# A change to a kernel

A Trainium2 kernel in raw Bass. Each change is traced through the code before it is run; then its result is given, and at the end why.

## The inputs

From the reference program:

~~~python
kernel_name = 'mk_seq_postln_d2_jaxref_r4_19a700'
~~~

The reference program's inputs, by name, type and shape:

~~~text
L0_attn_x: float32 [4, 2048, 256]
L0_attn_Wqkvg: float32 [1024, 256]
L0_attn_bqkvg: float32 [1024]
L0_attn_wave_frequency: float32 [16]
L0_attn_wave_damping: float32 [16]
L0_attn_wave_phase: float32 [16]
L0_attn_field_coupling: float32 [16, 16]
L0_attn_Wout: float32 [256, 256]
L0_attn_bout: float32 [256]
L0_ffn_sim_matrix: float32 [256, 16]
L0_ffn_gates: float32 [16]
L0_ffn_q_proj: float32 [16, 256, 64]
L0_ffn_k_proj: float32 [16, 256, 64]
L0_ffn_v_proj: float32 [16, 256, 64]
L0_ffn_o_proj: float32 [16, 64, 256]
L1_attn_W_in: float32 [256, 1024]
L1_attn_conv_w: float32 [512, 1, 4]
L1_attn_conv_b: float32 [512]
L1_attn_W_x: float32 [512, 32]
L1_attn_W_dt: float32 [512, 512]
L1_attn_b_dt: float32 [512]
L1_attn_A_log: float32 [16]
L1_attn_D: float32 [512]
L1_attn_W_out: float32 [512, 256]
L1_ffn_router_indices: int32 [512, 2]
L1_ffn_routing_weights: float32 [512, 8]
L1_ffn_gate_up_proj: float32 [8, 256, 512]
L1_ffn_gate_up_proj_bias: float32 [8, 512]
L1_ffn_down_proj: float32 [8, 256, 256]
L1_ffn_down_proj_bias: float32 [8, 256]
~~~

## The kernel

This version passes the check below. Parts that the changes do not touch are left out, as marked.

~~~python
import math
from contextlib import ExitStack
import concourse.bass as bass
from concourse import mybir
F32 = mybir.dt.float32
F32R = mybir.dt.float32r
BF16 = mybir.dt.bfloat16
I32 = mybir.dt.int32
ALU = mybir.AluOpType
ACT = mybir.ActivationFunctionType
AX = mybir.AxisListType
P = 128
BATCH, SEQ, D = 4, 2048, 256
TILES = SEQ // P
CHUNK = 512
CHUNKS = SEQ // CHUNK
KC = D // P
EPS = 1e-5
HEADS, HD, FIELD = 16, 16, 512
LAST = FIELD - 2
EXPERTS, EHD = 16, 64
QKV = 3 * EHD
INNER, STATE, TAPS = 512, 16, 4
KI = INNER // P
MOE_E, MOE_TOK, MOE_F = 8, 512, 256
LIMIT, ALPHA = 7.0, 1.702
MASKED = -1e30
HALF = SEQ // 2
def build_program(nc, t, out):
# ... lines 30 to 32 left out
    bc_dram = nc.dram_tensor("bc_rows", (2 * STATE, SEQ), F32).ap()
    top = ExitStack()
    with top:
        copies = {}
        def tile(stack, name, shape, dt=F32):
            copies[name] = copies.get(name, 0) + 1
            named = name if copies[name] == 1 else f"{name}_{copies[name]}"
            return stack.enter_context(nc.sbuf_tensor(named, shape, dt))
        sems = {}
        def sem(name):
            if name not in sems:
                sems[name] = nc.alloc_semaphore(name=name)
            return sems[name]
        def clear(names_before):
            numbers = [h.num for n, h in sems.items() if n not in names_before]
            nc.gpsimd.sem_clear(range(min(numbers), max(numbers) + 1))
# ... lines 49 to 51 left out
                nc.release_semaphore(sems.pop(name))
        PS = top.enter_context(nc.psum_tensor("PS", [P, 8 * CHUNK], F32))
        def bank(i, n=1):
            return PS[:, i * CHUNK:(i + n) * CHUNK]
        ident = tile(top, "ident", [P, P])
# ... lines 57 to 63 stand in the diff
            rstd = tile(s, name + "_rstd", [P, tiles])
            var_ready, rstd_ready = sem(name + "_var_ready"), sem(name + "_rstd_ready")
            norm_done, tr_ready = sem(name + "_norm_done"), sem(name + "_tr_ready")
            tr_copied = sem(name + "_tr_copied")
            class Steps:
                done = norm_done
                copied = tr_copied
                @staticmethod
                def statistics(dve, g):
                    dve.drain()
                    for i in range(4 * g, 4 * g + 4):
                        dve.bn_stats(stats[:, i, :], tok[:, i, :])
                    dve.drain()
# ... lines 77 to 94 stand in the diff
                def transpose(pe, g):
                    pe.wait_ge(norm_done, g + 1)
                    for p in (2 * g, 2 * g + 1):
                        if p >= 2:
                            pe.wait_ge(tr_copied, p - 1)
                        for k in range(KC):
                            for j in range(2):
                                o = bank(tr_bank + p % 2)[:, k * 256 + j * P:k * 256 + (j + 1) * P]
                                last = pe.transpose(o, tok[:, 2 * p + j, k * P:(k + 1) * P], ident[:, :])
                        last.then_inc(tr_ready, 1)
                @staticmethod
                def copy(act, g):
                    for p in (2 * g, 2 * g + 1):
                        act.wait_ge(tr_ready, p + 1)
                        act.activation(xT[:, :, 256 * p:256 * p + 256],
                                       bank(tr_bank + p % 2).rearrange("p (k n) -> p k n", k=KC),
                                       ACT.Copy).then_inc(tr_copied, 1)
# ... lines 112 to 123 left out
        layer0(nc, t, out, top, tile, sem, sems, clear, release, bank, ident, ones, half_pow, layer_norm, kpad, x2_dram,
               x2T_dram)
        layer1(nc, t, out, top, tile, sem, sems, clear, bank, ident, ones, layer_norm, x2_dram, x2T_dram,
               bc_dram)
def layer0(nc, t, out, top, tile, sem, sems, clear, release, bank, ident, ones, half_pow, layer_norm, kpad, x2_dram,
           x2T_dram):
    with ExitStack() as L:
# ... lines 131 to 143 left out
        xT = tile(L, "xT", [P, KC, SEQ])
        with ExitStack() as s:
# ... lines 146 to 167 left out
            with nc.Block() as block:
                @block.sync
                def _(sp):
# ... lines 171 to 180 left out
                    sp.dma_start(xT[:, :, :], t["xT"][0].rearrange("(k p) n -> p k n", p=P)).then_inc(big, 16)
# ... lines 182 to 200 left out
                def _(act):
# ... lines 202 to 206 left out
                    act.activation(sm[:, 1:2], sm[:, 0:1], ACT.Exp, scale=-1.0).then_inc(a1, 1)
# ... lines 208 to 210 left out
                    act.activation(decay[:, :], tf[:, :], ACT.Exp, scale=sm[:, 3:4]).then_inc(a1, 1)
# ... lines 212 to 216 left out
                    act.activation(wmoh[0][:, :, :], wmoh_in[:, :, :], ACT.Copy).then_inc(hi_ready, 1)
                    act.activation(wo[0][:, :, :], wo_in[:, :, :], ACT.Copy).then_inc(hi_ready, 1)
                @block.vector
                def _(dve):
# ... lines 221 to 227 left out
                    dve.tensor_scalar(sm[:, 3:4], sm[:, 3:4], -1.0, None, ALU.mult).then_inc(v1, 1)
# ... lines 229 to 304 left out
        tok = tile(L, "tok", [P, TILES, D])
        ss, rs = tile(L, "ss", [P, TILES]), tile(L, "rs", [P, TILES])
        with nc.Fori(0, BATCH) as b:
            with ExitStack() as s:
                wave_branch(nc, t, b, s, tile, sem, bank, ident, tok, xT, wqkvg, bq, bg_half, bout, wout, toep,
                            cct, layer_norm, simn, half_pow, ss, rs)
            with ExitStack() as s:
                head_mixture(nc, t, b, s, tile, sem, bank, ident, half_pow, tok, xT, wmoh, wo, simn, gate_sig, causal,
# ... lines 313 to 316 left out
def wave_branch(nc, t, b, s, tile, sem, bank, ident, tok, xT, wqkvg, bq, bg_half, bout, wout, toep, cct,
# ... lines 318 to 330 left out
    with nc.Block() as block:
        @block.sync
        def _(sp):
            sp.dma_start(tok[:, :, :], t["x"][b].rearrange("(i p) d -> p i d", p=P)).then_inc(sem("tok_in"), 16)
# ... lines 335 to 367 left out
        def _(dve):
# ... lines 369 to 373 left out
            for u, (c, n) in enumerate(units):
# ... lines 375 to 382 left out
                dve.scalar_tensor_tensor(deposit, bank(4 * w + 2), bq[:, 2 * KC + c:2 * KC + c + 1],
                                         qf[:, 1, :], ALU.add, ALU.mult).then_inc(used, 1)
# ... lines 385 to 394 left out
    tr, trc, cv, cvc, fcr = (sem(n) for n in ("dep_tr", "dep_copied", "conv_ready", "conv_copied", "field_ready"))
    wd, mm, su = sem("wave_done"), sem("wout_ready"), sem("wout_used")
# ... lines 397 to 400 left out
    with nc.Block() as block:
        @block.tensor
        def _(pe):
# ... lines 404 to 410 left out
            for sc in range(4):
                for c in range(KC):
                    last = pe.transpose(bank(sc)[:, c * P:(c + 1) * P], conv[:, c, sc * P:(sc + 1) * P], ident[:, :])
                last.then_inc(tr, 1)
            pe.wait_ge(trc, 4)
            for c in range(KC):
                steps = [(0, 0)] + [(e, sc) for sc in range(1, 4) for e in range(2)] + [(1, 0)]
                for q, (e, sc) in enumerate(steps):
                    for j in range(4):
                        h = c * 8 + 2 * j + e
                        last = pe.matmul(bank(4 + c)[32 * j:32 * j + 32, sc * P:FIELD], dpad[:, sc, h, :],
                                         toep[:, h, 0:FIELD - sc * P], start=(q == 0), stop=(q == len(steps) - 1),
                                         tile_position=(0, 32 * j))
# ... lines 424 to 430 left out
            for i in range(TILES):
                pe.wait_ge(wd, i // 4 + 1)
                if i >= 5:
                    pe.wait_ge(su, i - 4)
# ... lines 435 to 437 left out
                last.then_inc(mm, 1)
# ... lines 439 to 445 left out
        def _(act):
            for c in range(KC):
                act.wait_ge(cv, c + 1)
                act.activation(conv[:, c, :], bank(4 + c), ACT.Copy).then_inc(cvc, 1)
            for g in range(TILES // 4):
                act.wait_ge(ln1.done, g + 1)
# ... lines 452 to 470 left out
        def _(dve):
            for sc in range(4):
                dve.wait_ge(tr, sc + 1)
# ... lines 474 to 487 left out
            for g in range(TILES // 4):
                for i in range(4 * g, 4 * g + 4):
                    dve.wait_ge(mm, i + 1)
                    dve.tensor_tensor(tok[:, i, :], tok[:, i, :], bank(i % 5)[:, 0:D], ALU.add).then_inc(su, 1)
# ... lines 492 to 495 left out
def head_mixture(nc, t, b, s, tile, sem, bank, ident, half_pow, tok, xT, wmoh, wo, simn, gate_sig, causal, ident_bf,
# ... lines 497 to 504 left out
    with ExitStack() as g:
# ... lines 506 to 516 left out
        pr, pa, pu, au, qr, qt, qc, ql, hi, lo = (sem(n) for n in (
# ... lines 518 to 523 left out
        with nc.Block() as block:
            @block.gpsimd
            def _(pool):
                pool.memset(v[:, :, EHD:P], 0.0)
                for i in range(TILES):
                    pool.wait_ge(hi, i + 1)
                    if i >= 2:
                        pool.wait_ge(pr, SLABS * (i - 1))
# ... lines 532 to 536 left out
            def _(pe):
# ... lines 538 to 553 left out
                for i in range(TILES):
                    pe.wait_ge(lo, i + 1)
                    for j in range(SLABS):
# ... lines 557 to 566 left out
                        last.then_inc(pr, 1)
# ... lines 568 to 576 left out
            def _(dve):
# ... lines 578 to 588 left out
                def gating(half):
# ... lines 590 to 596 left out
                    dve.tensor_tensor(lg[:, w, :], bank(5 + 2 * half)[:, 0:TILES // 2 * EXPERTS].rearrange("p (i e) -> p i e", e=EXPERTS),
                                      wide(rs[:, w]), ALU.mult).then_inc(lt, 1)
# ... lines 599 to 626 left out
                    dve.tensor_tensor(rw[:, w, :], ex[:, w, :], wide(ss[:, w]), ALU.mult).then_inc(gd, 1)
                gating(0)
                for i in range(TILES):
                    if i == 1:
                        gating(1)
                    for e in range(4, EXPERTS):
                        if e == 4 or expert_slab(e) > expert_slab(e - 1):
                            dve.wait_ge(pr, SLABS * i + expert_slab(e) + 1)
# ... lines 635 to 640 left out
                        done = (e + 1) * QKV // CHUNK - e * QKV // CHUNK
                        if done:
                            op.then_inc(pu, done)
# ... lines 644 to 657 left out
            def _(act):
                def round_x(i):
                    if i >= 2:
                        act.wait_ge(pr, SLABS * (i - 1))
                    act.activation(xhi[:, i % 2, :, :], xT[:, :, i * P:(i + 1) * P], ACT.Copy).then_inc(hi, 1)
                def weigh(i):
# ... lines 664 to 667 left out
                    for e in range(4):
                        if e in (0, 2):
                            act.wait_ge(pr, SLABS * i + expert_slab(e) + 1)
                        act.activation(acc[:, i % 2, e, :], expert(e), ACT.Copy, scale=rw[:, i, e:e + 1]).then_inc(pa, 1)
# ... lines 672 to 692 left out
    with ExitStack() as g:
# ... lines 694 to 697 left out
        scale = 1.0 / math.sqrt(EHD)
        sr, mr, pr, tr, tc, pv, ou = (sem(n) for n in (
# ... lines 700 to 704 left out
        with nc.Block() as block:
# ... lines 706 to 711 left out
            def _(pe):
                def scores(i):
                    tile_q = slice(i * P, (i + 1) * P)
                    for n in range(first[i], first[i + 1]):
                        _, c, keys = chunks[n]
                        if i and c < first[i] - first[i - 1]:
                            pe.wait_ge(pr, first[i - 1] + c + 1)
# ... lines 719 to 738 left out
                for i in range(TILES):
                    if i + 1 < TILES:
                        scores(i + 1)
                    for n in range(first[i], first[i + 1]):
                        _, c, keys = chunks[n]
                        pe.wait_ge(pr, n + 1)
# ... lines 745 to 750 left out
                        last.then_inc(tr, 1)
# ... lines 752 to 755 left out
            def _(dve):
                def maximum(i):
# ... lines 758 to 767 left out
                    dve.tensor_scalar(mneg[:, i:i + 1], top, -scale, None, ALU.mult).then_inc(mr, 1)
                def result(i):
                    dve.wait_ge(pr, first[i + 1])
# ... lines 771 to 778 left out
                for i in range(TILES):
                    if i + 1 < TILES:
                        maximum(i + 1)
                    for n in range(first[i], first[i + 1]):
                        keys = chunks[n][2]
                        dve.wait_ge(tr, n + 1)
# ... lines 785 to 791 left out
            def _(act):
                for i in range(TILES):
                    act.wait_ge(mr, i + 1)
                    for n in range(first[i], first[i + 1]):
                        _, c, keys = chunks[n]
                        act.activation(prob[:, i % 2, c * CHUNK:c * CHUNK + keys], bank(c)[:, 0:keys], ACT.Exp,
                                       bias=mneg[:, i:i + 1], scale=scale, accum_out=den[:, i, c:c + 1])\
                           .then_inc(pr, 1)
    heads.close()
    with ExitStack() as g:
# ... lines 802 to 804 left out
        mr, tr, th, tc, yr, yu, st = (sem(n) for n in (
# ... lines 806 to 808 left out
        with nc.Block() as block:
            @block.sync
            def _(sp):
                for g in range(TILES // 4):
                    rows = slice(4 * g * P, 4 * (g + 1) * P)
                    sp.wait_ge(ln2.done, g + 1)
                    sp.dma_start(x2_dram[b][rows, :].rearrange("(i p) d -> p i d", p=P),
                                 tok[:, 4 * g:4 * g + 4, :]).then_inc(st, 16)
                    sp.wait_ge(ln2.copied, 2 * g + 2)
                    sp.dma_start(x2T_dram[b].rearrange("(k p) n -> p k n", p=P)[:, :, rows],
                                 x2T[:, :, rows]).then_inc(st, 16)
                sp.wait_ge(st, 2 * 16 * TILES // 4)
            @block.gpsimd
            def _(pool):
                for i in range(TILES):
                    if i >= 2:
                        pool.wait_ge(tr, 2 * i - 2)
# ... lines 826 to 833 left out
            def _(pe):
# ... lines 835 to 842 left out
                for i in range(TILES):
# ... lines 844 to 847 left out
                    for h in range(2):
# ... lines 849 to 851 left out
                        last.then_inc(tr, 1)
# ... lines 853 to 860 left out
            def _(dve):
                def add(i):
                    dve.wait_ge(yr, i + 1)
                    dve.tensor_tensor(tok[:, i, :], tok[:, i, :], bank(4 + i % 2)[:, 0:D], ALU.add).then_inc(yu, 1)
# ... lines 865 to 886 left out
            def _(act):
                for i in range(TILES):
                    for h in range(2):
                        act.wait_ge(tr, 2 * i + h + 1)
                        if i >= 2:
                            act.wait_ge(yr, i - 1)
                        act.activation(mix_hi[:, i % 2, 4 * h:4 * h + 4, :],
                                       bank(2 * (i % 2) + h).rearrange("p (k n) -> p k n", k=4),
                                       ACT.Copy).then_inc(th, 1)
# ... lines 896 to 899 left out
def layer1(nc, t, out, top, tile, sem, sems, clear, bank, ident, ones, layer_norm, x2_dram, x2T_dram, bc_dram):
    with ExitStack() as L:
        kept = tile(L, "kept", [P, MOE_TOK // P, D])
        with ExitStack() as W:
# ... lines 904 to 906 left out
            w_x = tile(W, "w_x", [P, KI, 2 * STATE])
# ... lines 908 to 911 left out
            tok = tile(W, "tok1", [P, TILES, D])
            xT = tile(W, "x2T", [P, KC, SEQ])
            w_x_in, w_out, turned0 = shared[:, 0:2, :], shared[:, 2:4, :].rearrange("p a (c d) -> p (a c) d", d=D), shared
            ld, av = sem("l1_loaded"), sem("a_ready")
            first_xT = [sem(f"first_x2T{half}") for half in range(2)]
            with nc.Block() as block:
# ... lines 918 to 932 left out
                def _(act):
# ... lines 934 to 937 left out
                    act.mul(w_x[:, :, STATE:2 * STATE], w_x[:, :, STATE:2 * STATE], 0.5)
                @block.vector
                def _(dve):
                    dve.wait_ge(av, 1)
                    dve.tensor_scalar(a_neg[:, :], a_neg[:, :], -1.0, None, ALU.mult)
                    for m in range(KI):
                        dve.tensor_scalar(skip[:, m, :], ident[:, :], dskip[:, m:m + 1], 0.5, ALU.mult, ALU.mult)
            with ExitStack() as s:
                u = tile(s, "u", [P, KI, SEQ])
                dt = tile(s, "dt", [P, KI, SEQ])
                dtu = tile(s, "dtu", [P, KI, SEQ])
                b_cols = tile(s, "b_cols", [P, TILES, STATE])
                da = tile(s, "da", [P, 2, KI, CHUNK])
                h = tile(s, "h", [P, 2, KI, CHUNK])
                hc = tile(s, "hc", [P, 2, 2, CHUNK])
# ... lines 953 to 965 stand in the diff
                with ExitStack() as g:
                    J = project(g, first_xT, 1)
                    with nc.Block() as block:
                        @block.sync
# ... lines 970 to 985 left out
                with nc.Fori(0, BATCH - 1) as it:
                    with ExitStack() as g:
                        S = scan(g)
                        O = finish(g, BATCH - 1 - it, BATCH - 2 - it, S)
# ... lines 990 to 1018 left out
                with ExitStack() as g:
                    S = scan(g)
                    O = finish(g, 0, None, S)
                    with nc.Block() as block:
                        @block.sync
                        def _(sp):
                            S.sync(sp)
                            O.sync(sp)
                            O.stored(sp)
                        @block.gpsimd
                        def _(pool):
                            S.gpsimd(pool)
                            O.gpsimd(pool)
                        @block.tensor
                        def _(pe):
                            S.tensor(pe, O)
                            O.tensor(pe)
                        @block.scalar
                        def _(act):
                            S.scalar(act, O)
                            O.scalar(act)
                        @block.vector
# ... lines 1041 to 1059 stand in the diff
    bcr, bcc, bt, bk, dr, mn, ln, du, dd, ct = (sem(n) for n in (
        "bc_ready", "bc_copied", "b_turned", "b_cols_kept", "dt_mm", "dt_min", "dt_ln", "dt_used", "dtu_ready",
        "bc_stored"))
    ht, hk, hp, hb, cl = (sem(n) for n in ("head_turned", "head_kept", "head_times_b", "head_b_ready", "head_c_loaded"))
    units = [(half, m) for half in range(2) for m in range(KI)]
    U, AHEAD = 2 * KI, KI + 2
    bc_bank, dt_bank = [0, 2], [2, 0, 2, 0, 2, 0, 2, 0]
    class Steps:
        @staticmethod
# ... lines 1069 to 1082 stand in the diff
        @staticmethod
        def gpsimd(pool):
            if before is not None:
                pool.wait_ge(*before.products)
            pool.memset(xin[:, :, 0:TAPS - 1], 0.0).then_inc(z, 1)
        @staticmethod
        def tensor(pe):
            def in_proj(v):
# ... lines 1091 to 1093 left out
                if m == 0:
                    pe.wait_ge(xT_ready[half], 16 * xT_parts)
                if v == 0 and before is not None:
                    pe.wait_ge(before.w_in_loaded, 16)
                for j in range(2):
                    n = 2 * half + j
                    for k in range(KC):
                        last = pe.matmul(bank(4 + 2 * (v % 2) + j), w_x_in[:, k, m * P:(m + 1) * P],
                                         xT[:, k, n * CHUNK:(n + 1) * CHUNK], start=(k == 0), stop=(k == KC - 1))
                last.then_inc(pr, 1)
            def u_proj(where, rows, weights, half, ready):
                for j in range(2):
                    n = 2 * half + j
                    for k in range(KI):
                        last = pe.matmul(bank(where + j)[0:rows, :], weights(k),
                                         u[:, k, n * CHUNK:(n + 1) * CHUNK], start=(k == 0), stop=(k == KI - 1))
                last.then_inc(ready, 1)
            def bc_proj(half):
                pe.wait_ge(uu, KI * (half + 1))
                if half:
# ... lines 1114 to 1125 stand in the diff
                if v == 1:
                    pe.wait_ge(bk, 1)
                if v >= 2:
                    pe.wait_ge(du, v - 1)
                u_proj(dt_bank[v], P, lambda k: w_dt[:, k, m * P:(m + 1) * P], half, dr)
            def turn_first():
                pe.wait_ge(dd, KI)
                pe.wait_ge(cp, U)
                for c in range(4):
                    for m in range(KI):
                        op = pe.transpose(bank(4 + c)[:, m * P:(m + 1) * P], dtu[:, m, c * P:(c + 1) * P], ident[:, :])
                    op.then_inc(ht, 1)
            def first_to_channels():
                pe.wait_ge(hp, 4)
                for m in range(KI):
                    for c in range(4):
                        op = pe.transpose(bank(4 + m)[:, c * P:(c + 1) * P],
                                          tok[:, 2 * c:2 * c + 2, :].rearrange("p i d -> p (i d)")[:, m * P:(m + 1) * P],
                                          ident[:, :])
                op.then_inc(hb, 1)
            for v in range(AHEAD):
# ... lines 1147 to 1162 left out
        @staticmethod
        def scalar(act):
            def taps_in(v):
                half, m = units[v]
                w, src = v % 3, bank(4 + 2 * (v % 2), 2)
                act.wait_ge(pr, v + 1)
                if v >= 3:
                    act.wait_ge(uu, v - 2)
                act.activation(xc[:, w, :], src, ACT.Identity, bias=cb[:, m:m + 1], scale=cw[:, m, TAPS - 1:TAPS])
                if half == 0:
                    act.activation(halo[:, m, :], src[:, HALF - TAPS + 1:HALF], ACT.Copy)
                else:
                    act.wait_ge(cp, m + 1)
                    act.activation(xin[:, w, 0:TAPS - 1], halo[:, m, :], ACT.Copy)
                act.activation(xin[:, w, TAPS - 1:], src, ACT.Copy).then_inc(cp, 1)
            def tanh(v):
                act.wait_ge(cv, v + 1)
                act.activation(th[:, v % 2, :], xc[:, v % 3, :], ACT.Tanh).then_inc(tr, 1)
# ... lines 1181 to 1193 stand in the diff
                x = dtu[:, m, half * HALF:(half + 1) * HALF]
                act.wait_ge(mn, v + 1)
                act.activation(x, x, ACT.Exp).then_inc(ln, 1)
                act.wait_ge(ln, 2 * v + 1)
                act.activation(x, x, ACT.Ln, bias=1.0).then_inc(ln, 1)
            def keep_first(c):
                act.wait_ge(ht, c + 1)
                act.activation(turned0[:, c, :], bank(4 + c), ACT.Copy).then_inc(hk, 1)
            def first_decay():
                act.wait_ge(uu, U)
                act.wait_ge(du, KI)
                act.activation(da[:, 0, :, :], dt[:, :, 0:CHUNK], ACT.Exp, scale=a_neg[:, 0:1])
            def first_times_b(n):
                if n == 0:
                    act.wait_ge(hk, 4)
                    if before is not None:
                        before.stored(act)
                for c in range(4):
                    act.activation(tok[:, 8 * n + 2 * c:8 * n + 2 * c + 2, :].rearrange("p i d -> p (i d)"), turned0[:, c, :],
                                   ACT.Copy, scale=b_cols[:, c, n:n + 1]).then_inc(hp, 1)
            taps_in(0)
            for v in range(1, AHEAD):
# ... lines 1216 to 1239 left out
        def vector(dve):
            def conv(v):
                m, w = units[v][1], v % 3
                dve.wait_ge(cp, v + 1)
                for j in range(TAPS - 1):
                    op = dve.scalar_tensor_tensor(xc[:, w, :], xin[:, w, j:j + HALF], cw[:, m, j:j + 1],
                                                  xc[:, w, :], ALU.mult, ALU.add)
# ... lines 1247 to 1249 left out
            def silu(v):
                half, m = units[v]
                dve.wait_ge(tr, v + 1)
                dve.scalar_tensor_tensor(u[:, m, half * HALF:(half + 1) * HALF], th[:, v % 2, :], 1.0,
                                         xc[:, v % 3, :], ALU.add, ALU.mult).then_inc(uu, 1)
            def clip(v):
                half, m = units[v]
                dve.wait_ge(dr, v + 1)
                dve.tensor_scalar(dtu[:, m, half * HALF:(half + 1) * HALF], bank(dt_bank[v], 2), bdt[:, m:m + 1],
                                  40.0, ALU.add, ALU.min).then_inc(mn, 1)
            def softplus(v):
                half, m = units[v]
                at = slice(half * HALF, (half + 1) * HALF)
                dve.wait_ge(ln, 2 * v + 2)
                dve.scalar_tensor_tensor(dt[:, m, at], bank(dt_bank[v], 2), bdt[:, m:m + 1], dtu[:, m, at],
                                         ALU.add, ALU.max).then_inc(du, 1)
                dve.drain()
                dve.tensor_tensor(dtu[:, m, at], dt[:, m, at], u[:, m, at], ALU.mult).then_inc(dd, 1)
# ... lines 1268 to 1298 stand in the diff
    bt_at = [tok[:, 8 * w:8 * w + 8, :].rearrange("p (c i) d -> p c (i d)", c=4) for w in range(2)]
    hc_at = [hc[:, 0, :, :], hc[:, 1, :, :], kept[:, :, :].rearrange("p (m i) d -> p m (i d)", m=2)]
    steps = [(q, n) for q in range(QUARTERS) for n in range(N)]
    S = len(steps)
    fills = [("turn", 0, c) for c in range(4)]
    for s_, (q, n) in enumerate(steps):
# ... lines 1305 to 1313 left out
    def span(q):
        return slice(q * CHUNK, (q + 1) * CHUNK)
    def fill_bank(x):
        return bank(BS + number[x] % 4)
    class Steps:
# ... lines 1319 to 1321 left out
        def tensor(pe, after):
# ... lines 1323 to 1351 left out
            def gather(s_, j):
# ... lines 1353 to 1362 left out
                if j == 1:
                    c, m = n // 4, n % 4
                    at = q * CHUNK + c * P
                    op = pe.matmul(bank(Y + c)[:, m * P:(m + 1) * P], u[:, m, at:at + P], skip[:, m, :],
                                   start=False, stop=(n == N - 1), skip_group_check=True)
                op.then_inc(yr, 1)
            done = number["b", 1, 0]
            for s_ in range(S):
                for m in range(KI):
                    while s_ + 1 < S and done <= number["b", s_ + 1, m]:
                        fill(fills[done])
                        done += 1
                    if s_ and m % 2:
                        gather(s_ - 1, m // 2)
            after.z_proj(pe, 0)
            gather(S - 1, 0)
            gather(S - 1, 1)
            after.z_proj(pe, 1)
        @staticmethod
        def sync(sp):
            for s_, (q, n) in enumerate(steps):
# ... lines 1384 to 1389 stand in the diff
        def scalar(act, after):
            def keep_turned(q, c):
                x = ("turn", q, c)
                act.wait_ge(xt, 4 * (q - 1) + c + 1)
                act.activation(turned(q)[:, c, :], fill_bank(x), ACT.Copy).then_inc(xd, 1)
            def times_b(s_, c):
# ... lines 1396 to 1401 left out
                act.activation(bt_at[s_ % 2][:, c, :], turned(q)[:, c, :], ACT.Copy,
                               scale=b_cols[:, 4 * q + c, n:n + 1]).then_inc(pd, 1)
            def decay(s_):
# ... lines 1405 to 1407 left out
                act.activation(da[:, s_ % 2, :, :], dt[:, :, span(q)], ACT.Exp, scale=a_neg[:, n:n + 1]).then_inc(dr, 1)
            def save(s_):
                q, n = steps[s_]
                if q + 1 < QUARTERS:
                    act.wait_ge(sd, KI * (s_ + 1))
                    act.activation(state[:, n, :], h[:, s_ % 2, :, CHUNK - 1], ACT.Copy).then_inc(sv, 1)
            def keep_y(q):
                act.wait_ge(yr, 2 * N * (q + 1))
                for c in range(4):
                    act.activation(turned(q)[:, c, :], bank(Y + c), ACT.Copy).then_inc(yd, 1)
# ... lines 1418 to 1430 left out
            after.z_tanh(act, 0)
            keep_y(QUARTERS - 1)
        @staticmethod
        def gpsimd(pool):
# ... lines 1435 to 1440 stand in the diff
                    if p >= 3:
                        pool.wait_ge(yr, p - 2)
                    pool.tensor_tensor(hc_at[p % 3], h[:, s_ % 2, 2 * j:2 * j + 2, :],
                                       c_sb[:, s_ % 3, :].unsqueeze(1).broadcast_to([P, 2, CHUNK]), ALU.mult)\
                        .then_inc(hr, 1)
        @staticmethod
        def vector(dve):
            for s_, (q, n) in enumerate(steps):
                for m in range(KI):
# ... lines 1450 to 1454 left out
                    if m == 0 and 2 <= s_:
                        dve.wait_ge(sv, min(s_ - 1, (QUARTERS - 1) * N))
                    first = state[:, n, m:m + 1] if q else 0.0
                    dve.tensor_tensor_scan(h[:, s_ % 2, m, :], da[:, s_ % 2, m, :],
                                           fill_bank(("b", s_, m)), first, ALU.mult, ALU.add).then_inc(sd, 1)
    return Steps
def output(nc, b, ahead, g, tile, sem, bank, ident, tok, xT, w_z, w_x_in, w_out, w_in_dram, w_out_dram, dt, dtu, turned0,
           x2_dram, x2T_dram, kept, layer_norm, out, scanned):
    def turned(q):
        return turned_at(turned0, dtu, q)
    th = dtu[:, :, (CHUNKS - 1) * CHUNK:CHUNKS * CHUNK].rearrange("p (w j) n -> p w j n", w=2)
    xT_in = [sem(f"next_x2T{half}") for half in range(2)]
    pr, tr, yt, zu, mm, su, kp, st = (sem(n) for n in ("z_proj", "z_tanh", "y_turned", "z_used", "out_mm",
                                                       "out_used", "tokens_kept", "out_stored"))
# ... lines 1469 to 1476 stand in the diff
        added = su
        xT_ready = xT_in
        w_in_loaded = w_in_in
        products = scanned.products
        @staticmethod
        def z_proj(pe, u):
# ... lines 1483 to 1485 left out
            if u >= 2:
                pe.wait_ge(zu, u - 1)
            for j in range(2):
                m = 2 * h + j
                for k in range(KC):
                    last = pe.matmul(bank(Z + 2 * (u % 2) + j), w_z[:, k, m * P:(m + 1) * P],
                                     xT[:, k, n * CHUNK:(n + 1) * CHUNK], start=(k == 0), stop=(k == KC - 1))
            last.then_inc(pr, 1)
        @staticmethod
        def tensor(pe):
            def project(n):
# ... lines 1497 to 1499 left out
                pe.wait_ge(zu, 2 * n + 2)
                for i in range(4 * n, 4 * n + 4):
                    if i >= 2:
                        pe.wait_ge(su, i - 1)
                    for k in range(KI):
                        last = pe.matmul(bank(O + i % 2)[:, 0:D], dt[:, k, i * P:(i + 1) * P], w_out[:, k, :],
                                         start=(k == 0), stop=(k == KI - 1))
                    last.then_inc(mm, 1)
            for u, (n, h) in enumerate(units):
                if u >= 2:
                    Steps.z_proj(pe, u)
                if u == 0:
                    pe.wait_ge(*scanned.y_kept_half)
                if u >= 1:
                    pe.wait_ge(zu, u)
                for j in range(2):
                    m = 2 * h + j
                    for c in range(CHUNK // P):
                        last = pe.transpose(bank(YB + j)[:, c * P:(c + 1) * P],
                                            turned(n)[:, c, m * P:(m + 1) * P], ident[:, :])
                last.then_inc(yt, 1)
                if n and h:
                    project(n - 1)
# ... lines 1523 to 1535 stand in the diff
            if u >= 2:
                act.wait_ge(zu, u - 1)
            act.activation(th[:, u % 2, :, :], bank(Z + 2 * (u % 2), 2).rearrange("p (j n) -> p j n", j=2),
                           ACT.Tanh, scale=0.5).then_inc(tr, 1)
# ... lines 1540 to 1549 stand in the diff
                n, h = units[u]
                at = slice(n * CHUNK, (n + 1) * CHUNK)
                dve.wait_ge(tr, u + 1)
                dve.scalar_tensor_tensor(th[:, u % 2, :, :], th[:, u % 2, :, :], 1.0,
                                         bank(Z + 2 * (u % 2), 2).rearrange("p (j n) -> p j n", j=2),
                                         ALU.add, ALU.mult)
                dve.drain()
# ... lines 1557 to 1566 stand in the diff
                if g + 1 < CHUNKS:
                    gate(2 * g + 2)
                    gate(2 * g + 3)
                for i in range(4 * g, 4 * g + 4):
                    dve.wait_ge(mm, i + 1)
                    if i % 4 == 0:
# ... lines 1573 to 1593 stand in the diff
            for n in range(CHUNKS):
                sp.dma_start(tok[:, 4 * n:4 * n + 4, :],
                             x2_dram[b].rearrange("(i p) d -> p i d", p=P)[:, 4 * n:4 * n + 4, :])\
                  .then_inc(loaded[n], 16)
            sp.wait_ge(yt, 2)
            sp.dma_start(w_out, w_out_dram.rearrange("(k p) n -> p k n", p=P)).then_inc(w_out_in, 16)
            if ahead is not None:
                sp.dma_start(w_x_in, w_in_dram[:, 0:INNER].rearrange("(k p) n -> p k n", p=P)).then_inc(w_in_in, 16)
                for n in range(CHUNKS):
                    at = slice(n * CHUNK, (n + 1) * CHUNK)
                    sp.wait_ge(pr, 2 * n + 2)
# ... lines 1605 to 1611 stand in the diff
        def stored(sp):
            sp.wait_ge(st, 16 * TILES // 4)
    return Steps
def experts(nc, t, out, s, tile, sem, bank, ident, ones, tok, layer_norm):
    MT = MOE_TOK // P
    st = sem("moe_out_stored")
    ln5 = layer_norm("ln5", s, tok, tiles=MT)
# ... lines 1619 to 1628 left out
    x3T = tile(s, "x3T", [P, KC, MOE_TOK])
    gate = tile(s, "gate", [P, 2, KC, MOE_TOK])
    up = tile(s, "up", [P, 2, KC, MOE_TOK])
    th = tile(s, "moe_th", [P, 2, KC, MOE_TOK])
    inter = tile(s, "inter", [P, 2, KC, MOE_TOK])
    ld, tr, tc = sem("moe_loaded"), sem("x3_tr"), sem("x3_copied")
    gr, gm, gt, iu, ir, dr, du, rt = (sem(n) for n in (
        "gu_ready", "gate_clipped", "gate_tanh", "gu_used", "inter_ready", "down_ready", "down_used", "route_ready"))
    with nc.Block() as block:
        @block.sync
        def _(sp):
# ... lines 1640 to 1649 left out
            sp.wait_ge(ln5.done, 1)
            sp.dma_start(out[0, 0:MOE_TOK, :].rearrange("(i p) d -> p i d", p=P), tok[:, 0:MT, :]).then_inc(st, 16)
            sp.wait_ge(st, 16)
# ... lines 1653 to 1657 left out
        def _(pe):
# ... lines 1659 to 1661 left out
            last.then_inc(tr, 1)
# ... lines 1663 to 1689 left out
        def _(act):
            act.wait_ge(tr, 1)
            act.activation(x3T[:, :, :], bank(0, 2).rearrange("p (k n) -> p k n", k=KC), ACT.Copy).then_inc(tc, 1)
            for e in range(MOE_E):
                act.wait_ge(gm, e + 1)
                act.activation(th[:, e % 2, :, :], gate[:, e % 2, :, :], ACT.Tanh, scale=ALPHA / 2).then_inc(gt, 1)
        @block.vector
        def _(dve):
# ... lines 1698 to 1710 left out
            def collect(e):
                for i in range(MT):
                    dve.wait_ge(dr, MT * e + i + 1)
                    dve.scalar_tensor_tensor(tok[:, i, :], bank(4 + i)[:, 0:D], cnt[:, i, e:e + 1], tok[:, i, :],
                                             ALU.mult, ALU.add).then_inc(du, 1)
            for e in range(MOE_E):
# ... lines 1717 to 1733 left out
                dve.tensor_tensor(inter[:, w, :, :], gate[:, w, :, :], up[:, w, :, :], ALU.mult).then_inc(ir, 1)
# ... lines 1735 to 1790 left out
~~~

## The check

Each version is built for the chip and then run in the instruction-level simulator with its race detector on. The run must end, and the outputs must be finite and agree with the reference within bounds. A version can fail by a data race, a semaphore race, a deadlock, NaN or inf, wrong values, a read of memory that it has not written, or a refusal by the build. The simulator fills memory that was never written with NaN and refuses most reads of bytes that still belong to an earlier tile.

## Change 1, to the kernel above

~~~diff
--- before.py
+++ after.py
@@ -57,7 +57,7 @@
         ones = tile(top, "ones", [P, P])
         eps_pow = tile(top, "eps_pow", [P, TILES])
         half_pow = tile(top, "half_pow", [P, TILES])
-        def layer_norm(name, s, tok, xT=None, tiles=TILES, tr_bank=6):
+        def layer_norm(name, s, tok, xT=None, tiles=TILES, tr_bank=6, times=1):
             stats = tile(s, name + "_stats", [P, tiles, 6])
             mv = tile(s, name + "_mv", [P, tiles, 2])
             var = tile(s, name + "_var", [P, tiles])
@@ -77,18 +77,22 @@
                     for i in range(4 * g, 4 * g + 4):
                         dve.bn_aggr(mv[:, i, :], stats[:, i, :])
                     dve.drain()
-                    dve.tensor_scalar(var[:, 4 * g:4 * g + 4], mv[:, 4 * g:4 * g + 4, 1], EPS, None,
-                                      ALU.add).then_inc(var_ready, 1)
+                    if times == 2:
+                        dve.tensor_scalar(var[:, 4 * g:4 * g + 4], mv[:, 4 * g:4 * g + 4, 1], 1.0 + EPS, EPS * EPS,
+                                          ALU.mult, ALU.add).then_inc(var_ready, 1)
+                    else:
+                        dve.tensor_scalar(var[:, 4 * g:4 * g + 4], mv[:, 4 * g:4 * g + 4, 1], EPS, None,
+                                          ALU.add).then_inc(var_ready, 1)
                 @staticmethod
                 def root(pool, g):
                     pool.wait_ge(var_ready, g + 1)
                     w = slice(4 * g, 4 * g + 4)
                     pool.tensor_tensor(rstd[:, w], var[:, w], eps_pow[:, w], ALU.pow).then_inc(rstd_ready, 1)
                 @staticmethod
-                def scale(dve, g):
+                def scale(dve, g, to=None):
                     dve.wait_ge(rstd_ready, g + 1)
                     for i in range(4 * g, 4 * g + 4):
-                        last = dve.tensor_scalar(tok[:, i, :], tok[:, i, :], mv[:, i, 0:1], rstd[:, i:i + 1],
+                        last = dve.tensor_scalar((tok if to is None else to)[:, i, :], tok[:, i, :], mv[:, i, 0:1], rstd[:, i:i + 1],
                                                  ALU.subtract, ALU.mult)
                     last.then_inc(norm_done, 1)
                 @staticmethod
@@ -953,13 +957,14 @@
                 c_sb = tile(s, "c_sb", [P, 3, CHUNK])
                 state = tile(s, "state", [P, STATE, KI])
                 halo = tile(s, "halo", [P, KI, TAPS - 1])
+                late_rows = sem("late_rows_stored")
                 outside = set(sems)
                 def project(g, xT_ready, xT_parts, before=None):
                     return projection(nc, tile, sem, bank, ident, xT, w_x_in, w_dt, w_x, cw, cb, bdt, a_neg, bc_dram, u, dt,
-                                      dtu, b_cols, turned0, tok, da, h, hc, c_sb, halo, xT_ready, xT_parts, before)
+                                      dtu, b_cols, turned0, tok, da, h, hc, c_sb, halo, late_rows, xT_ready, xT_parts, before)
                 def scan(g):
                     return selective_scan(nc, sem, bank, ident, tok, u, dt, dtu, b_cols, turned0, skip, a_neg, bc_dram,
-                                          kept, da, h, hc, c_sb, state)
+                                          kept, da, h, hc, c_sb, state, late_rows)
                 def finish(g, b, ahead, scanned):
                     return output(nc, b, ahead, g, tile, sem, bank, ident, tok, xT, w_z, w_x_in, w_out, t["W_in"], t["W_out"],
                                   dt, dtu, turned0, x2_dram, x2T_dram, kept, layer_norm, out, scanned)
@@ -1041,19 +1046,18 @@
                         def _(dve):
                             S.vector(dve)
                             O.vector(dve)
-                            O.third_last(dve)
-                            O.very_last(dve)
+                            O.last_scale(dve)
         with ExitStack() as s:
             experts(nc, t, out, s, tile, sem, bank, ident, ones, kept, layer_norm)
 def turned_at(turned0, dtu, q):
     return turned0[:, :, :] if q == 0 else dtu[:, :, (q - 1) * CHUNK:q * CHUNK]
 def projection(nc, tile, sem, bank, ident, xT, w_x_in, w_dt, w_x, cw, cb, bdt, a_neg, bc_dram, u, dt, dtu, b_cols,
-               turned0, tok, da, h, hc, c_sb, halo, xT_ready, xT_parts, before=None):
+               turned0, tok, da, h, hc, c_sb, halo, late_rows, xT_ready, xT_parts, before=None):
     WIDE = TAPS - 1 + HALF
     xin = h[:, :, :, :].rearrange("p a m n -> p (a m n)")[:, 0:3 * WIDE].rearrange("p (w n) -> p w n", w=3)
     slots = da[:, :, :, :].rearrange("p a m n -> p (a m n)")
     xc = slots[:, 0:3 * HALF].rearrange("p (w n) -> p w n", w=3)
-    bc = slots[0:2 * STATE, 3 * HALF:4 * HALF]
+    bc = slots[0:4 * STATE, 3 * HALF:3 * HALF + CHUNK]
     th = hc[:, :, :, :].rearrange("p a m n -> p a (m n)")
     pr, cp, cv, tr, uu, z = (sem(n) for n in (
         "in_proj", "in_copied", "conv_done", "tanh_ready", "u_ready", "pad_zeroed"))
@@ -1069,14 +1073,16 @@
         def sync(sp):
             for half in range(2):
                 sp.wait_ge(bcc, half + 1)
-                sp.dma_start(bc_dram[:, half * HALF:(half + 1) * HALF], bc[:, :]).then_inc(ct, 16)
+                for j in range(2):
+                    n = 2 * half + j
+                    sp.dma_start(bc_dram[:, n * CHUNK:(n + 1) * CHUNK], bc[2 * STATE * j:2 * STATE * (j + 1), :])\
+                      .then_inc(late_rows if half else ct, 16)
                 if half == 0:
-                    sp.wait_ge(ct, 16)
+                    sp.wait_ge(ct, 2 * 16)
                     for n in range(3):
                         sp.dma_start(c_sb[:, n, :], bc_dram[STATE + n, 0:CHUNK].partition_broadcast(P)).then_inc(cl, 16)
         @staticmethod
         def stored(sp):
-            sp.wait_ge(ct, 2 * 16)
             sp.wait_ge(cl, 3 * 16)
             if before is not None:
                 before.stored(sp)
@@ -1114,12 +1120,17 @@
                     pe.wait_ge(du, U - 1)
                 elif before is not None:
                     pe.wait_ge(before.added, TILES)
-                u_proj(bc_bank[half], 2 * STATE, lambda k: w_x[:, k, :], half, bcr)
+                for k in range(KI):
+                    for j in range(2):
+                        n, rows = 2 * half + j, slice(2 * STATE * j, 2 * STATE * (j + 1))
+                        last = pe.matmul(bank(bc_bank[half])[rows, :], w_x[:, k, :], u[:, k, n * CHUNK:(n + 1) * CHUNK],
+                                         start=(k == 0), stop=(k == KI - 1), tile_position=(0, 2 * STATE * j))
+                last.then_inc(bcr, 1)
             def turn_b(half):
                 pe.wait_ge(bcc, half + 1)
-                for i in range(HALF // P):
-                    last = pe.transpose(bank(bc_bank[half])[:, i * STATE:(i + 1) * STATE],
-                                        bc[0:STATE, i * P:(i + 1) * P], ident[0:STATE, 0:STATE])
+                for i in range(CHUNK // P):
+                    last = pe.transpose(bank(bc_bank[half])[:, i * 4 * STATE:(i + 1) * 4 * STATE],
+                                        bc[:, i * P:(i + 1) * P], ident[0:4 * STATE, 0:4 * STATE])
                 last.then_inc(bt, 1)
             def dt_proj(v):
                 half, m = units[v]
@@ -1181,13 +1192,14 @@
             def copy_bc(half):
                 act.wait_ge(bcr, half + 1)
                 if half:
-                    act.wait_ge(ct, 16)
-                act.activation(bc[:, :], bank(bc_bank[half], 2)[0:2 * STATE, :], ACT.Copy).then_inc(bcc, 1)
+                    act.wait_ge(ct, 2 * 16)
+                act.activation(bc[:, :], bank(bc_bank[half])[0:4 * STATE, :], ACT.Copy).then_inc(bcc, 1)
             def keep_b(half):
                 act.wait_ge(bt, half + 1)
                 n = HALF // P
-                act.activation(b_cols[:, half * n:(half + 1) * n, :],
-                               bank(bc_bank[half])[:, 0:n * STATE].rearrange("p (i n) -> p i n", n=STATE),
+                act.activation(b_cols[:, half * n:(half + 1) * n, :].rearrange("p (j i) n -> p j i n", j=2),
+                               bank(bc_bank[half])[:, 0:2 * n * STATE]
+                               .rearrange("p (i j c) -> p j i c", j=2, c=2 * STATE)[:, :, :, 0:STATE],
                                ACT.Copy).then_inc(bk, 1)
             def exp_ln(v):
                 half, m = units[v]
@@ -1268,31 +1280,24 @@
             dve.wait_ge(z, 1)
             conv(0)
             if before is not None:
-                before.third_last(dve)
+                before.last_scale(dve)
             for v in range(1, AHEAD):
                 conv(v)
-                if before is not None and v == 1:
-                    before.very_last(dve)
                 silu(v - 1)
             clip(0)
             for v in range(AHEAD, U):
                 conv(v)
                 silu(v - 1)
+                softplus(v - AHEAD)
                 clip(v - AHEAD + 1)
-                softplus(v - AHEAD)
             silu(U - 1)
-            for v in range(U - AHEAD, KI):
-                if v + 1 < KI:
+            for v in range(U - AHEAD, U):
+                softplus(v)
+                if v + 1 < U:
                     clip(v + 1)
-                softplus(v)
-            clip(KI)
-            for v in range(KI + 1, U):
-                clip(v)
-                softplus(v - 1)
-            softplus(U - 1)
     return Steps
 def selective_scan(nc, sem, bank, ident, tok, u, dt, dtu, b_cols, turned0, skip, a_neg, bc_dram, kept, da, h, hc, c_sb,
-                   state):
+                   state, late_rows):
     def turned(q):
         return turned_at(turned0, dtu, q)
     QUARTERS, N = CHUNKS, STATE
@@ -1384,6 +1389,8 @@
                 if s_ < 3:
                     continue
                 sp.wait_ge(hr, 2 * (s_ - 3) + 2)
+                if s_ == 2 * N:
+                    sp.wait_ge(late_rows, 2 * 16)
                 sp.dma_start(c_sb[:, s_ % 3, :], bc_dram[N + n, span(q)].partition_broadcast(P))\
                   .then_inc(cl[s_ % 3], 16)
         @staticmethod
@@ -1435,6 +1442,8 @@
             for s_ in range(S):
                 if s_ >= 3:
                     pool.wait_ge(cl[s_ % 3], 16 * (s_ // 3))
+                if s_ == 2 * N:
+                    pool.sem_clear(late_rows)
                 for j in range(2):
                     p = 2 * s_ + j
                     pool.wait_ge(sd, KI * s_ + 2 * j + 2)
@@ -1469,8 +1478,8 @@
     loaded = [sem(f"tok2_in{n}") for n in range(CHUNKS)]
     w_in_in, w_out_in = sem("w_in_loaded"), sem("w_out_loaded")
     Z, YB, O = 4, 0, 2
-    ln3 = layer_norm("ln3", g, tok)
-    ln4 = layer_norm("ln4", g, tok)
+    ln34 = layer_norm("ln34", g, tok, times=2)
+    ln3 = layer_norm("ln3", g, tok, tiles=4) if ahead is None else None
     LAST_GROUP = TILES // 4 - 1
     units = [(n, h) for n in range(CHUNKS) for h in range(KI // 2)]
     class Steps:
@@ -1523,13 +1532,8 @@
             project(CHUNKS - 1)
         @staticmethod
         def scalar(act):
-            def keep():
-                act.wait_ge(ln3.done, 1)
-                act.activation(kept[:, :, :], tok[:, 0:MOE_TOK // P, :], ACT.Copy).then_inc(kp, 1)
             for u in range(1, len(units)):
                 Steps.z_tanh(act, u)
-                if u == 5:
-                    keep()
         @staticmethod
         def z_tanh(act, u):
             act.wait_ge(pr, u + 1)
@@ -1540,10 +1544,9 @@
         @staticmethod
         def gpsimd(pool):
             for g in range(TILES // 4):
-                ln3.root(pool, g)
-                if g:
-                    ln4.root(pool, g - 1)
-            ln4.root(pool, TILES // 4 - 1)
+                if g == 0 and ahead is None:
+                    ln3.root(pool, 0)
+                ln34.root(pool, g)
         @staticmethod
         def vector(dve):
             def gate(u):
@@ -1557,10 +1560,6 @@
                 dve.wait_ge(yt, u + 1)
                 dve.tensor_tensor(dt[:, 2 * h:2 * h + 2, at], th[:, u % 2, :, :],
                                   bank(YB, 2).rearrange("p (j n) -> p j n", j=2), ALU.mult).then_inc(zu, 1)
-            def second_statistics(g):
-                if g == 0:
-                    dve.wait_ge(kp, 1)
-                ln4.statistics(dve, g)
             gate(0)
             gate(1)
             for g in range(TILES // 4):
@@ -1573,21 +1572,16 @@
                         dve.wait_ge(loaded[g], 16)
                     dve.tensor_tensor(tok[:, i, :], tok[:, i, :], bank(O + i % 2)[:, 0:D], ALU.add)\
                        .then_inc(su, 1)
-                    if g and i % 4 == 0:
-                        ln3.scale(dve, g - 1)
+                    if g == 1 and i % 4 == 0 and ahead is None:
+                        ln3.scale(dve, 0, kept)
                     if g and i % 4 == 1:
-                        second_statistics(g - 1)
-                    if g > 1 and i % 4 == 2:
-                        ln4.scale(dve, g - 2)
-                ln3.statistics(dve, g)
-            ln4.scale(dve, LAST_GROUP - 1)
-        @staticmethod
-        def third_last(dve):
-            ln3.scale(dve, LAST_GROUP)
-            ln4.statistics(dve, LAST_GROUP)
-        @staticmethod
-        def very_last(dve):
-            ln4.scale(dve, LAST_GROUP)
+                        ln34.scale(dve, g - 1)
+                if g == 0 and ahead is None:
+                    ln3.statistics(dve, 0)
+                ln34.statistics(dve, g)
+        @staticmethod
+        def last_scale(dve):
+            ln34.scale(dve, LAST_GROUP)
         @staticmethod
         def sync(sp):
             sp.wait_ge(*scanned.b_turned)
@@ -1605,7 +1599,7 @@
                     sp.dma_start(xT[:, :, at], x2T_dram[ahead].rearrange("(k p) n -> p k n", p=P)[:, :, at])\
                       .then_inc(xT_in[n // 2], 16)
             for g in range(TILES // 4):
-                sp.wait_ge(ln4.done, g + 1)
+                sp.wait_ge(ln34.done, g + 1)
                 sp.dma_start(out[b][4 * g * P:4 * (g + 1) * P, :].rearrange("(i p) d -> p i d", p=P),
                              tok[:, 4 * g:4 * g + 4, :]).then_inc(st, 16)
         @staticmethod
~~~

### Trace

1. Hunks, in order.
   - `layer_norm` gains `times`; with 2, the variance line becomes `v*(1+EPS)+EPS*EPS`. `scale` gains `to`.
   - New semaphore `late_rows`, made before `outside = set(sems)` and passed to projection and scan.
   - `third_last`/`very_last` become `last_scale`.
   - `bc` shrinks from `slots[0:32, 3072:4096]` to `slots[0:64, 3072:3584]`.
   - `sync` stores two row blocks per half: half 0 counts on `ct`, half 1 on `late_rows`. `stored` loses `sp.wait_ge(ct, 2 * 16)`.
   - `bc_proj` uses column tiles; `turn_b`, `copy_bc` and `keep_b` follow the new layout.
   - DVE runs `softplus` before the next `clip`.
   - Scan: SP waits on `late_rows` at step 32, and Pool clears it there.
   - Output: `ln34` replaces `ln3` then `ln4`; `ln3` (4 tiles) writes `kept` in the last batch only; the ACT copy `keep` goes.

2. Is the fused norm right? After one norm the variance is v/(v+e). The second root multiplies the first into 1/sqrt((v+e)(v/(v+e)+e)) = 1/sqrt(v(1+e)+e²). The mean after the first norm is 0. The new line computes exactly this, and `root` raises it to `eps_pow` as before.

3. Is `kept` filled properly? With `ahead is None`, at g=0 DVE runs `ln3.statistics(dve, 0)`, then `ln34.statistics(dve, 0)`. Pool runs `ln3.root(pool, 0)`, then `ln34.root(pool, 0)`, the same order. At i=4 `ln3.scale(dve, 0, kept)` reads tok tiles 0..3; at i=5 `ln34.scale(dve, 0)` overwrites them, later on the same queue. `kept` also serves as `hc_at[2]`, but PE's last `gather` precedes `project`, and DVE passed `mm` >= 5 first, so those reads are over. Earlier batches no longer write `kept` here, and the experts follow the last batch only.

4. Removed waits of `keep`: `kp` and ACT's wait on `ln3.done`. Both served the copy out of tok, which is gone. `last_scale` waits for `rstd_ready` 4, from Pool's fourth `ln34.root`. The store waits `ln34.done` g+1, four increments in all.

5. `bc_proj` at half 0: k=0 has j=0 writing bank 0 rows 0:32 and j=1 rows 32:64, then k=1..3. Two groups are open in one bank. The Trainium skill's PSUM page clears written-bits per bank and 32-partition quadrant, and these are different quadrants, so `start` of j=1 leaves j=0 alone. `tile_position=(0, 32*j)` matches the output's start partition. Column count is 512, one bank.

6. Layout: `turn_b` turns `bc[:, i*128:+128]`, 64 x 128, into columns i*64..+64; i=0..3 fills 256 columns. `keep_b` reads 2*8*16 = 256 columns as (i, j, c), c=32, keeping c<16. Target `b_cols` index is 8*half + 4*j + i, which is token chunk 2*half+j, tile i. Right. Bank 2 at half 1 is guarded by `pe.wait_ge(du, U - 1)`: `softplus(6)`, the last user of bank 2, is done.

7. DVE order: v=6 gives `conv(6)`, `silu(5)`, `softplus(0)`, `clip(1)`; v=7 gives `softplus(1)`, `clip(2)`; the tail is `softplus(2)`, `clip(3)` up to `softplus(7)`. Can it stall? `softplus(0)` needs `ln` 2, which needs `mn` 1 from the earlier `clip(0)`. `clip(2)` needs `dt_proj(2)`, which needs `du` 1, already given. At the end `bc_proj(1)` needs `du` 7 and `clip(7)` needs only `du` 6. ACT's and PE's exact sequences are left out, but each moved `clip` has only its own `exp_ln` behind it, and `ln` counts keep those in order. No cycle is visible.

8. `late_rows` clear: Pool at s_=32 first waits `cl[2]` >= 16*10. That load was issued by SP after `sp.wait_ge(late_rows, 2 * 16)`, so the wait precedes the clear. The next increments come from a projection whose PE work lies behind later gathers, which need `hr` from Pool after the clear. The end-of-iteration `clear` spans a number range; whether `late_rows` can fall inside rests on allocator numbering that is not printed.

9. Data in `bc_dram`: steps 0..31 read columns 0..1023, from half 0, which is covered by `sp.wait_ge(ct, 2 * 16)`. Step 32 onward is covered by the new wait. `copy_bc(1)` waits `ct` 32 before overwriting `bc`.

10. What did the removed `ct` wait in `stored` protect besides DRAM? It also ended the half 1 DMA's read of its source, `bc`. `da` is [P, 2, 4, 512], flat 4096; offset 3072 = 2048 + 2*512, so `bc` is `da[0:64, 1, 2, :]`. In the scan, `decay(1)` writes `da[:, s_ % 2, :, :]`, that is `da[:, 1]`, covering `bc`. Does anything order the half 1 DMA before it?

11. That DMA increments only `late_rows`. The only wait on it is SP's at s_=32. The rest of `stored` waits `cl` 48, whose DMAs were issued before the half 1 stores. Lines 1405 to 1407 of `decay` are unseen but unchanged, and the old code had no `late_rows`, so they cannot wait on it. `decay(1)` must run before step 1's scan, so step 32 lies far after it. The block boundary orders the engines' instructions, but the printed code always waits for DMA semaphores explicitly, as in `sp.wait_ge(st, ...)`. The Trainium skill's DMA page names the completion semaphore as the author's ordering, and queue position is not a substitute. So the two half 1 stores' read of 64 x 512 fp32 is unordered with an ACT write of the same bytes.

12. `first_decay` writes `da[:, 0]` only, so it misses `bc`; the conflict starts with `decay(1)` of the following scan, first for the opening projection.

13. Weighing: arithmetic, layout, banks and counts hold. The unordered SBUF read against `decay(1)` exists on every schedule as a missing order, though real timing may hide it from the values. A detector that goes by order should report it first. The remaining doubt is whether a block's end also waits for DMAs in flight. The forecast is a data race on `da`.

Verdict before the run: it fails with a data race (chance of passing: 27 in 100).

### Result

The version failed with a data race.

~~~text
RaceCondition: Single-core race (core 0)
WRITE(da) without proper synchronization with prior op READ(da) that updates late_rows_stored to 16, but this WRITE only waited on late_rows_stored >= 0. The prior op is SDMA packets on HWDGE queue of SP (qSPDynamicHW) engines 0,1,2,3,4,5,6,7,8,9,10,11,12,13,14,15 (#71 on engine 0).
Prior Instruction I-4600 :  SP DMACopy wait:S[bc_copied]>=2 out=[dt.float32@bc_rows_set+1024:[[2048, 32], [1, 512]]] in=[dt.float32@da_set+3072:[[4096, 32], [1, 512]]] queue=qSPDynamicHW mode=Copy oob_is_err=True cce_op=AluOpType.bypass single_packet=False ant_dge_precooked=True  update:S[late_rows_stored]+=16
Current Instruction I-8697 : ACT Activation out=[dt.float32@da_set+2048:[[4096, 128], [1, 2048]]] in=[dt.float32@dt_set:[[8192, 128], [2048, 4], [1, 512]], 0, dt.float32@a_neg_set+1:[[16, 128], [1, 1]], 0] func=ActivationFunctionType.Exp  update:S[decay_ready]++1
~~~

## Trying a fix

Steps 10 and 11 found this. SP's store I-4600 reads `bc` at `da+3072` and alone raises `late_rows_stored`; ACT's `decay(1)`, I-8697, writes `da+2048`, 2048 wide, counting 0. ACT needs its own wait for both late stores; restoring SP's in `stored` would undo the deferral.

~~~diff
--- before.py
+++ after.py
@@ -1413,4 +1413,6 @@
                 if s_ >= 2:
                     act.wait_ge(sd, KI * (s_ - 1))
+                if s_ == 1:
+                    act.wait_ge(late_rows, 2 * 16)
                 act.activation(da[:, s_ % 2, :, :], dt[:, :, span(q)], ACT.Exp, scale=a_neg[:, n:n + 1]).then_inc(dr, 1)
             def save(s_):
~~~

Both half 1 stores raise `late_rows` to 32 before ACT overwrites `da[:, 1]`. They are issued in the projection, so the wait cannot block them. Pool's clear at step 32 follows `sd` counts that depend on `decay(1)`, so it follows the new wait too. What remains is a hidden second fault: the number range of the end-of-iteration `clear`, or the reordered DVE sequence against left-out lines. A pass is the likelier outcome. Chance of passing: 79 in 100.

The patched version passed the check.

The run confirms that ACT's wait before `decay(1)` orders the overwrite after both stores; it was not run on a chip. The patch cures the fault and keeps the new semaphore, but the stores can now overlap the scan only up to `decay(1)`. SP's wait at step 32 then repeats an order it already has. Where the cause has I-4600 "alone raises", `.then_inc(late_rows if half else ct, 16)` makes both half 1 stores raise it.

## Why change 1 failed

The rule comes from the message and from the Trainium skill's DMA page: landing is known only from the full completion count. In the version before, `stored` waited for both halves' stores through `sp.wait_ge(ct, 2 * 16)`, which protected the overlap of `bc` with `da`. A chip has the same missing order, so overwritten rows could reach `bc_dram`; whether timing would hide it is not run.

The trace in hindsight. The forecast was right, and steps 10 and 11 decided it. The doubt of step 13, whether a block's end waits for DMAs in flight, is settled for SP's store: the detector gives it no such order. Step 11 rested partly on the unseen lines of `decay`, and the message bears it out. Step 7 left the unseen ACT and PE sequences open, and step 8 the number range of `clear`; the patched version keeps the semaphores and, but for one ACT wait, the sequences, and passes.

To carry over. When a DMA's completion wait is moved later or to another semaphore, check the DMA's source as well as its destination: if the source is a slice of a reused buffer, find the first later writer of that buffer and the wait that orders it.
